# A change to a kernel

A Trainium2 kernel in raw Bass. Each change is traced through the code before it is run; then its result is given, and at the end why.

## The inputs

From the reference program:

~~~python
kernel_name = 'mk_conv_seq_d4_conv_nhwc256_ffa9a0'
~~~

The reference program's inputs, by name, type and shape:

~~~text
x: float32 [2, 64, 64, 256]
L0_conv_Wq: float32 [256, 256]
L0_conv_Wk: float32 [256, 256]
L0_conv_Wv1: float32 [256, 256]
L0_conv_Wv2: float32 [256, 256]
L0_conv_Wo: float32 [256, 256]
L0_conv_ln_agg_g: float32 [256]
L0_conv_ln_agg_b: float32 [256]
L0_conv_W1: float32 [256, 512]
L0_conv_b1: float32 [512]
L0_conv_W2: float32 [512, 256]
L0_conv_b2: float32 [256]
L0_conv_ln_out_g: float32 [256]
L0_conv_ln_out_b: float32 [256]
L1_conv_ln_gamma: float32 [256]
L1_conv_ln_beta: float32 [256]
L1_conv_w_q: float32 [256, 256]
L1_conv_b_q: float32 [256]
L1_conv_w_k: float32 [256, 256]
L1_conv_b_k: float32 [256]
L1_conv_w_v: float32 [256, 256]
L1_conv_b_v: float32 [256]
L1_conv_w_p: float32 [256, 256]
L1_conv_b_p: float32 [256]
L2_conv_Wq: float32 [256, 256]
L2_conv_Wk: float32 [256, 256]
L2_conv_Wv1: float32 [256, 256]
L2_conv_Wv2: float32 [256, 256]
L2_conv_Wo: float32 [256, 256]
L2_conv_ln_agg_g: float32 [256]
L2_conv_ln_agg_b: float32 [256]
L2_conv_W1: float32 [256, 512]
L2_conv_b1: float32 [512]
L2_conv_W2: float32 [512, 256]
L2_conv_b2: float32 [256]
L2_conv_ln_out_g: float32 [256]
L2_conv_ln_out_b: float32 [256]
L3_conv_kernel: float32 [3, 3, 256]
~~~

## The kernel

This version passes the check below. Parts that the changes do not touch are left out, as marked.

~~~python
from contextlib import ExitStack
import numpy as np
import concourse.bass as bass
from concourse import mybir
F32 = mybir.dt.float32
F32R = mybir.dt.float32r
ALU = mybir.AluOpType
ACT = mybir.ActivationFunctionType
AX_X = mybir.AxisListType.X
AX_XY = mybir.AxisListType.XY
P = 128
B, N, E, H = 2, 64, 256, 8
D = E // H
KC = E // P
# ... lines 15 to 17 left out
BANK = 512
PAIRS = N // 2
# ... lines 20 to 23 left out
CH = E // 2
# ... lines 25 to 27 left out
TOK = N * N
KT = TOK // P
CHUNK = TOK // BANK
class Step:
    def __init__(self, half, odd, per=2):
        self.half, self.odd, self.per = half, odd, per
    def __add__(self, k):
        return Step(self.half, self.odd + k, self.per)
    def __sub__(self, k):
        return self + -k
    @property
    def slot(self):
        return self.odd % 2
    @property
    def pair(self):
        return self.half + self.odd // 2
    @property
    def number(self):
        return self.half * self.per + self.odd
CREDIT = 96
def after(step, per=1, nth=None):
    return step.number * per + (per if nth is None else nth) + CREDIT
def slot_after(step, dmas=1):
    return (step.pair + 1) * (16 * dmas) + CREDIT
# ... lines 52 to 54 left out
    for sem in quarter(sems, n):
        eng.sem_inc(sem, CREDIT)
def clear_share(eng, sems, n):
    for sem in quarter(sems, n):
        eng.sem_clear(sem)
def credit(nc, sems):
    with nc.Block() as block:
        @block.gpsimd
        def _(pool):
            credit_share(pool, sems, 0)
        @block.vector
        def _(dve):
            credit_share(dve, sems, 1)
        @block.scalar
        def _(act):
            credit_share(act, sems, 2)
        @block.sync
        def _(sp):
            credit_share(sp, sems, 3)
# ... lines 74 to 76 left out
        def _(pool):
            clear_share(pool, sems, 0)
        @block.vector
        def _(dve):
            clear_share(dve, sems, 1)
        @block.scalar
        def _(act):
            clear_share(act, sems, 2)
        @block.sync
        def _(sp):
            clear_share(sp, sems, 3)
def settle(eng, sem):
    eng.sem_inc(sem, 1)
# ... lines 90 to 102 left out
def triangle_layer(nc, consts, x, w, out, name):
    with ExitStack() as ctx:
        def sb(what, shape):
            return ctx.enter_context(nc.sbuf_tensor(f"{name}_{what}", shape, F32))
        def sem(what):
            return ctx.enter_context(nc.semaphore(f"{name}_{what}"))
        psum = ctx.enter_context(nc.psum_tensor(f"{name}_psum", [P, 8, BANK], F32))
        eye = consts["eye"][:, :]
# ... lines 111 to 121 left out
        def part(n):
# ... lines 123 to 150 left out
        out_toks = out.rearrange("b (s i) j c -> b s (i j) c", i=2)
        weights_in, b1_mm, b1_made, b_made = (sem(k) for k in ("weights_in", "b1_mm", "b1_made", "b_made"))
# ... lines 153 to 163 left out
        s = {k: sem(k) for k in names}
        with nc.Block() as block:
            @block.gpsimd
            def _(pool):
                credit_share(pool, s.values(), 0)
            @block.scalar
            def _(act):
                credit_share(act, s.values(), 1)
            @block.sync
            def _(sp):
                credit_share(sp, s.values(), 2)
            @block.vector
            def _(dve):
                credit_share(dve, s.values(), 3)
        rows_in, cols_in = (s["rows_in0"], s["rows_in1"]), (s["cols_in0"], s["cols_in1"])
        with nc.Fori(0, B) as b:
# ... lines 180 to 189 left out
            with nc.Block() as block:
# ... lines 191 to 194 left out
                def _(sp):
                    def load(g, i):
                        sp.wait_ge(s["xT_mm"], after(g - 2))
                        for t in range(2):
                            sp.dma_start(x_row[g.slot][:, t, :],
                                         x_toks[bass.ds(b, 1), bass.ds(i * 2 + t, 1)].rearrange("a s p c -> p (a s c)")
                                         ).then_inc(rows_in[g.slot], 16)
                            for j in range(2):
                                sp.dma_start(x_col[g.slot][N * j:N * j + N, t, :],
                                             x_cols[bass.ds(b, 1), bass.ds(i * 2 + t, 1), j].rearrange("a s r c -> r (a s c)")
                                             ).then_inc(cols_in[g.slot], 16)
                    def load_weights(sp):
# ... lines 207 to 209 left out
                        for g in range(4):
                            for h in range(2):
                                rows = slice(32 * g + 16 * h, 32 * g + 16 * h + 16)
                                sp.dma_start(wo[rows, :, :], wo_rows[g, h]).then_inc(weights_in, 16)
                        for dst, src in ((agg_g, w["ln_agg_g"]), (agg_b, w["ln_agg_b"]), (b1, w["b1"]), (b2, w["b2"])):
                            sp.dma_start(dst[:, :], src.rearrange("(k p) -> p k", p=P), allow_slow_non_contiguous=True).then_inc(weights_in, 16)
# ... lines 216 to 229 left out
                def _(pe):
                    def body(g, where):
                        nxt = g + 1
                        if where is None or g.odd < GROUPS - 1:
                            pe.wait_ge(rows_in[nxt.slot], slot_after(nxt, 2))
                            pe.wait_ge(cols_in[nxt.slot], slot_after(nxt, 4))
# ... lines 236 to 242 left out
                            mm.then_inc(s["xT_mm"], 1)
# ... lines 244 to 250 left out
                        if where is None or g.odd < GROUPS - 1:
                            if where is None:
                                pe.wait_ge(s["qkv_in"], (b + 1) * 48 + CREDIT)
# ... lines 254 to 265 left out
                        if where is not None:
# ... lines 267 to 269 left out
                            for l in range(4):
                                for r in range(R):
                                    for t in range(2):
                                        rows = slice(D * r, D * r + D)
# ... lines 274 to 280 left out
                def _(act):
                    def body(g, where):
                        nxt = g + 1
                        if where is None or g.odd < GROUPS - 1:
                            act.wait_ge(s["xT_mm"], after(nxt))
                            act.wait_ge(s["qk_mm"], after(nxt - 1))
                            nc.scalar.activation(rowT[:, :, :], psum[:, t_bank[0], :].rearrange("p (k n) -> p k n", k=KC),
                                                 ACT.Copy).then_inc(s["rowT_copy"], 1)
                        if where is not None:
                            i, u = where
                            act.wait_ge(s["v2_mm"], after(g))
                            for odd in range(2):
                                of = v2_psum[N * odd:N * odd + N, :, :].rearrange("p a (k h m) -> p h k m a", h=2, m=64)
                                for h in range(2):
                                    rows = slice(N * h, N * h + N)
                                    to = v2[rows, :, bass.ds((i * 2 + u) * 4, 4)].rearrange(
# ... lines 297 to 299 left out
                        if where is None or g.odd < GROUPS - 1:
                            act.wait_ge(s["qk_mm"], after(nxt))
                            act.wait_ge(s["scores_mm"], after(nxt - 2))
                            nc.scalar.activation(kT[nxt.slot][:, :, :],
                                                 psum[:, qk_bank[1], :].rearrange("p (t n) -> p t n", t=2),
                                                 ACT.Copy).then_inc(s["kT_copy"], 1)
# ... lines 306 to 312 left out
                def _(dve):
                    def body(g, where):
                        nxt = g + 1
                        if where is None or g.odd < GROUPS - 1:
                            dve.wait_ge(s["xT_mm"], after(nxt))
# ... lines 318 to 354 left out
            A, OW, T, V, Y, X, Z = (0, 1), 2, 3, 4, 5, 6, 7
# ... lines 356 to 375 left out
            def single_steps(eng, body):
                first = b * PAIRS
# ... lines 378 to 395 left out
            with nc.Block() as block:
                @block.sync
                def _(sp):
# ... lines 399 to 406 left out
                    def store(m, i):
                        sp.wait_ge(s["out_ready"], after(m))
                        sp.dma_start(out_toks[bass.ds(b, 1), bass.ds(i, 1)].rearrange("a s p c -> p (a s c)"),
                                     on).then_inc(s["out_stored"], 16)
# ... lines 411 to 428 left out
                def _(pe):
                    def unit(n, u):
# ... lines 431 to 443 left out
                        row, first = channels_of(u)
                        for at_ in range(CU):
                            c = first + at_
                            to, g = ((c // 64) * 2 + row) * N, c % 4
                            at_diag = (row * CH + c) * 32
                            mm = nc.tensor.matmul(psum[32 * g:32 * g + 32, OW, to:to + N],
                                                  v1_diag[:, at_diag:at_diag + 32], src[:, at_ * N:at_ * N + N],
                                                  start=(u == 0 and at_ < 4), stop=(u == NU - 1 and at_ >= CU - 4),
                                                  skip_group_check=True)
# ... lines 453 to 531 left out
                def _(act):
                    def body(n, prep, units, dense, last, i):
# ... lines 534 to 557 left out
                        if prep:
                            act.wait_ge(s["pairT_mm"], after(nxt))
                            act.wait_ge(s["v1_mm"], after(nxt - 1))
                            nc.scalar.activation(x_pairT, psum[:, V, 0:E], ACT.Copy).then_inc(s["pairT_copy"], 1)
# ... lines 562 to 585 left out
                        if prep:
                            act.wait_ge(s["v1_mm"], after(nxt))
                            act.wait_ge(s["v1_diag_zero"], b + 1 + CREDIT)
                            act.wait_ge(s["unit_mm"], after(nxt - 1, NU, LAST_FIRST_ROW + 1))
                            put_v1(0).then_inc(s["v1_low"], 1)
                        if units:
                            act.wait_ge(s["unit_mm"], after(n, NU))
                            act.wait_ge(s["wo_mm"], after(n - 1))
                            nc.scalar.activation(o_sb, psum[:, OW, 0:E].rearrange("p (k n) -> p k n", k=REGIONS),
                                                 ACT.Copy).then_inc(s["o_copy"], 1)
# ... lines 596 to 598 left out
                    def put_v1(row):
                        of = psum[N * row:N * row + N, V, E:2 * E].rearrange("p (k h q g) -> p h k q g", h=2, q=16, g=4)
                        for h in range(2):
                            first = v1_diag[N * h:N * h + N, CH * 32 * row + 16 * h:]
                            to = bass.AP(first.tensor, first.offset,
# ... lines 604 to 608 left out
                def _(dve):
                    def unit(n, k):
# ... lines 611 to 615 left out
                        nc.vector.tensor_tensor(prod_d[k % 2].rearrange("p (d j) -> p d j", d=CU), v2[:, c:c + CU, :],
                                                psum[:, A[n.slot], head * N:(head + 1) * N].unsqueeze(1).to_broadcast([P, CU, N]),
                                                ALU.mult).then_inc(s["d_ready"], 1)
                    def body(n, prep, units, dense, last, i):
                        nxt, prv, old = n + 1, n - 1, n - 2
                        if isinstance(i, int) and i == -1:
                            nc.vector.memset(psum[:, X, E:E + 8], 1.0).then_inc(s["small_set"], 1)
                            nc.vector.memset(eps, EPS_TRI).then_inc(s["small_set"], 1)
                            dve.wait_ge(s["small_set"], b * 2 + 2 + CREDIT)
# ... lines 625 to 627 left out
                        if dense:
# ... lines 629 to 631 left out
                            nc.vector.tensor_tensor(h0, h0, x_res, ALU.add).then_inc(s["h0_ready"], 1)
# ... lines 633 to 661 left out
                        if dense or last:
# ... lines 663 to 665 left out
                            nc.vector.scalar_tensor_tensor(tmp1, var_of, EPS_TRI, near, ALU.add, ALU.mult).then_inc(s["rstd"], 1)
                            dve.wait_ge(s["rstd"], after_root(n, 2))
                            nc.vector.scalar_tensor_tensor(tmp2, tmp1, -0.5, near, ALU.mult, ALU.mult).then_inc(s["rstd"], 1)
# ... lines 669 to 671 left out
                            nc.vector.scalar_tensor_tensor(rstd, tmp2, 1.5, near, ALU.add, ALU.mult).then_inc(s["rstd"], 1)
                            dve.wait_ge(s["rstd"], after_root(n, 4))
                            nc.vector.scalar_tensor_tensor(shift, mean_of, -1.0, rstd, ALU.mult, ALU.mult).then_inc(s["rstd"], 1)
# ... lines 675 to 679 left out
                    nc.vector.tensor_tensor(agg_b[:, :], agg_b[:, :], b2[:, :], ALU.add).then_inc(b_made, 1)
# ... lines 681 to 684 left out
                def _(pool):
                    def unit(n, k):
# ... lines 687 to 691 left out
                        nc.gpsimd.tensor_tensor(prod_p[k % 2].rearrange("p (d j) -> p d j", d=CU), v2[:, c:c + CU, :],
                                                a_sb[n.slot][:, h * N:(h + 1) * N].unsqueeze(1).to_broadcast([P, CU, N]),
                                                ALU.mult).then_inc(s["p_ready"], 1)
                    def body(n, prep, units, dense, last, i):
                        old = n - 2
                        if isinstance(i, int) and i == -1:
                            nc.gpsimd.memset(v1_diag, 0.0).then_inc(s["v1_diag_zero"], 1)
                        if units:
                            for u in range(0, 6):
                                unit(n, u)
                        if last:
                            pool.wait_ge(s["on_ready"], after(old))
                            nc.gpsimd.tensor_tensor(on, on, out_g[:, :], ALU.mult).then_inc(s["scaled"], 1)
                            pool.wait_ge(s["scaled"], after(old))
                            nc.gpsimd.tensor_tensor(on, on, out_b[:, :], ALU.add
                                                    ).then_inc(s["out_ready"], 1)
                    pair_steps(pool, body)
        clear(nc, [weights_in, b1_mm, b1_made, b_made, *s.values()])
def global_layer(nc, consts, x, w, xn_dram, q_dram, out):
    G = TOK // BANK
    T4 = BANK // P
    PT_SLOTS = 4
    scale = float(np.float32(E) ** np.float32(-0.5))
    with ExitStack() as ctx:
        def sb(what, shape, dtype=F32):
            return ctx.enter_context(nc.sbuf_tensor(f"global_{what}", shape, dtype))
        def sem(what):
            return ctx.enter_context(nc.semaphore(f"global_{what}"))
        psum = ctx.enter_context(nc.psum_tensor("global_psum", [P, 8, BANK], F32))
        eye = consts["eye"][:, :]
# ... lines 722 to 732 left out
        def part(n):
            at[0] += n
            return work[:, at[0] - n:at[0]]
        x_in = [part(T4 * E).rearrange("p (t c) -> p t c", t=T4) for _ in range(2)]
# ... lines 737 to 744 left out
        rows = [part(TOK) for _ in range(2)]
# ... lines 746 to 754 left out
        toks = x.rearrange("b (g i) j c -> b g (i j) c", g=G)
# ... lines 756 to 758 left out
        weights_in, wvT_mm, wvT_copy, bv_wide, fold_mm, fold_copy, bp_total = (
            sem(k) for k in ("weights_in", "wvT_mm", "wvT_copy", "bv_wide", "fold_mm", "fold_copy", "bp_total"))
# ... lines 761 to 767 left out
        s = {k: sem(k) for k in names}
        with nc.Block() as block:
            @block.sync
            def _(sp):
                n = 0
                for dst, src in ((wq, w["w_q"]), (wk, w["w_k"]), (wv, w["w_v"]), (wp, w["w_p"])):
                    sp.dma_start(dst[:, :, :], src.rearrange("(k p) n -> p k n", p=P)).then_inc(weights_in, 16)
                    n += 1
                for dst, src in ((bq, w["b_q"]), (bk, w["b_k"]), (bv, w["b_v"])):
                    sp.dma_start(dst[:, :], src.rearrange("(k p) -> p k", p=P), allow_slow_non_contiguous=True).then_inc(weights_in, 16)
                    n += 1
                for dst, src in ((gamma, w["ln_gamma"]), (beta, w["ln_beta"]), (bp, w["b_p"])):
                    sp.dma_start(dst[:, :], src.rearrange("(a n) -> a n", a=1).to_broadcast([P, E])).then_inc(weights_in, 16)
                    n += 1
                sp.wait_ge(weights_in, 16 * n)
# ... lines 783 to 801 left out
            def _(pool):
                credit_share(pool, s.values(), 0)
                credit_share(pool, s.values(), 1)
            @block.scalar
            def _(act):
                credit_share(act, s.values(), 2)
                credit_share(act, s.values(), 3)
            @block.vector
            def _(dve):
                dve.wait_ge(weights_in, 16 * WEIGHTS)
                nc.vector.tensor_copy(bv_rows[:, :, 0:P], bv[:, :].unsqueeze(2).to_broadcast([P, KC, P])).then_inc(bv_wide, 1)
                dve.wait_ge(wvT_mm, 1)
                nc.vector.tensor_copy(wvT[:, :, 0:E], psum[:, 0, :].rearrange("p (m c) -> p m c", m=KC)).then_inc(wvT_copy, 1)
                dve.wait_ge(fold_mm, 1)
                nc.vector.tensor_copy(wv[:, :, :], psum[:, 1, :].rearrange("p (k n) -> p k n", k=KC)).then_inc(fold_copy, 1)
                nc.vector.tensor_tensor(bp[:, :], bp[:, :], psum[:, 2, 0:E], ALU.add).then_inc(bp_total, 1)
                dve.wait_ge(fold_copy, 1)
                dve.wait_ge(bp_total, 1)
        x_loaded, xn_stored, q_stored = ((s[k + "0"], s[k + "1"]) for k in ("x_in", "xn_out", "q_out"))
        qT_loaded, res_loaded, y_stored = ((s[k + "0"], s[k + "1"]) for k in ("qT_in", "res_in", "y_out"))
        with nc.Fori(0, B) as b:
# ... lines 823 to 831 left out
            with nc.Block() as block:
                @block.sync
                def _(sp):
                    def load(g, i):
                        sp.wait_ge(s["centred"], after(g - 2, T4))
                        sp.dma_start(x_in[g.slot], toks[bass.ds(b, 1), bass.ds(i, 1)].rearrange("a g (t p) c -> p (a g t) c", p=P)
                                     ).then_inc(x_loaded[g.slot], 16)
                    def store(g, i):
                        sp.wait_ge(s["xn_ready"], after(g))
                        sp.dma_start(xn_toks[bass.ds(b, 1), bass.ds(i, 1)].rearrange("a g (t p) c -> p (a g t) c", p=P),
                                     xn[g.slot]).then_inc(xn_stored[g.slot], 16)
                        sp.wait_ge(s["q_copy"], after(g, KC))
                        for k in range(KC):
                            sp.dma_start(q_dram[bass.ds(b, 1), k, :, bass.ds(i * BANK, BANK)].rearrange("a p n -> p (a n)"),
                                         qT_out[g.slot][:, k, :]).then_inc(q_stored[g.slot], 16)
# ... lines 847 to 855 left out
                    for g in (G - 2, G - 1):
                        sp.wait_ge(xn_stored[g % 2], slot_after(Step(half, g)))
                        settle(sp, s["sp_settled"])
                        sp.wait_ge(q_stored[g % 2], slot_after(Step(half, g), KC))
                    settle(sp, s["sp_settled"])
                @block.vector
                def _(dve):
                    def norm(g):
                        dve.wait_ge(x_loaded[g.slot], slot_after(g))
# ... lines 865 to 874 left out
                        nc.vector.tensor_scalar(variance, mv.rearrange("p (t a) -> p t a", a=2)[:, :, 1], EPS_GLOBAL, None,
                                                ALU.add).then_inc(s["variance"], 1)
# ... lines 877 to 879 left out
                        for t in range(T4):
                            nc.vector.tensor_scalar(centred[:, t, :], x_in[g.slot][:, t, :], mv[:, 2 * t:2 * t + 1],
                                                    rstd[:, t:t + 1], ALU.subtract, ALU.mult).then_inc(s["centred"], 1)
                    def body(g, i, norms, ahead, now):
                        if norms:
                            norm(g + 2)
                        if now:
                            keys, tiles = bass.ds(i * BANK, BANK), bass.ds(i * T4, T4)
                            dve.wait_ge(s["k_sum"], after(g, KC))
                            high_part(nc.vector, k_high[:, :, keys], k_sum).then_inc(s["k_high"], 1)
                            dve.wait_ge(s["v_mm"], after(g))
                            v_psum = psum[:, 6:8, :].rearrange("p a (t c) -> p (a t) c", c=E)
                            high_part(nc.vector, v_high[:, tiles, :], v_psum).then_inc(s["v_high"], 1)
                            dve.wait_ge(s["v_high"], after(g))
                            nc.vector.tensor_tensor(v_low[:, tiles, :], v_psum, v_high[:, tiles, :].bitcast(F32), ALU.subtract
                                                    ).then_inc(s["v_low"], 1)
                    group_steps(dve, body)
                @block.gpsimd
                def _(pool):
                    def body(g, i, low):
                        pool.wait_ge(s["centred"], after(g, T4))
                        pool.wait_ge(xn_stored[(g - 2).slot], slot_after(g - 2))
                        pool.wait_ge(s["xT_mm"], after(g - 2))
                        nc.gpsimd.tensor_tensor(xn[g.slot], centred, gamma[:, :].unsqueeze(1).to_broadcast([P, T4, E]),
                                                ALU.mult).then_inc(s["scaled"], 1)
                        pool.wait_ge(s["scaled"], after(g))
                        nc.gpsimd.tensor_tensor(xn[g.slot], xn[g.slot], beta[:, :].unsqueeze(1).to_broadcast([P, T4, E]),
                                                ALU.add).then_inc(s["xn_ready"], 1)
                        if low:
                            split(g - 2, i - 2)
# ... lines 910 to 923 left out
                def _(pe):
# ... lines 925 to 930 left out
                    def body(g, i, norms, ahead, now):
# ... lines 932 to 937 left out
                        if ahead:
# ... lines 939 to 943 left out
                            mm.then_inc(s["xT_mm"], 1)
# ... lines 945 to 954 left out
                def _(act):
                    def body(g, i, norms, ahead, now):
                        if now:
                            act.wait_ge(s["q_mm"], after(g))
                            act.wait_ge(q_stored[(g - 2).slot], slot_after(g - 2, KC))
# ... lines 960 to 971 left out
                        if ahead:
                            act.wait_ge(s["xT_mm"], after(g + 1))
                            act.wait_ge(s["v_mm"], after(g - 1))
                            for k in range(KC):
                                nc.scalar.activation(xnT[(g + 1).slot][:, k, :], psum[:, k, :], ACT.Copy).then_inc(s["xT_copy"], 1)
# ... lines 977 to 991 left out
            with nc.Block() as block:
                @block.sync
                def _(sp):
                    def load(m, i):
                        sp.wait_ge(s["q_low"], after(m - 2))
                        sp.dma_start(qT[m.slot], q_dram[bass.ds(b, 1), :, :, bass.ds(i * P, P)].rearrange("a k p n -> p (a k) n")
                                     ).then_inc(qT_loaded[m.slot], 16)
# ... lines 999 to 1002 left out
                    def store(m, i):
                        sp.wait_ge(s["y_ready"], after(m))
                        sp.dma_start(out_tiles[bass.ds(b, 1), bass.ds(i, 1)].rearrange("a s p c -> p (a s c)"),
                                     y[m.slot]).then_inc(y_stored[m.slot], 16)
                    half = b * HALF
                    for m in range(2):
                        load(Step(half, m), m)
                        load_res(Step(half, m), m)
                    load(Step(half, 2), 2)
                    with sp.Fori(0, HALF - 2) as i:
                        for u in range(2):
                            load(Step(half + i, 3 + u), i * 2 + 3 + u)
                            load_res(Step(half + i, 2 + u), i * 2 + 2 + u)
                            store(Step(half + i, u), i * 2 + u)
                    for m in range(KT - 4, KT):
                        if m + 3 < KT:
                            load(Step(half, m + 3), m + 3)
                        if m + 2 < KT:
                            load_res(Step(half, m + 2), m + 2)
                        store(Step(half, m), m)
                    for m in (KT - 2, KT - 1):
                        sp.wait_ge(y_stored[m % 2], slot_after(Step(half, m)))
                    settle(sp, s["sp_settled"])
                @block.tensor
                def _(pe):
                    def body(n, scores, probs, dense, i):
                        nxt, prv = n + 1, n - 1
                        def run(what, c):
                            if what == "S" and scores:
# ... lines 1032 to 1037 left out
                                keys = slice(c * BANK, (c + 1) * BANK)
                                for k in range(KC):
                                    for at_, (q_part, k_part) in enumerate(((q_high, k_high), (q_high, k_low), (q_low, k_high))):
# ... lines 1041 to 1043 left out
                            if what == "T" and probs:
# ... lines 1045 to 1049 left out
                                for t in range(T4):
                                    mm = nc.tensor.transpose(psum[:, TB[c % 2], t * P:t * P + P],
                                                             rows[n.slot][:, c * BANK + t * P:c * BANK + (t + 1) * P], eye)
                                mm.then_inc(s["pT_mm"], 1)
                            if what == "V" and probs:
# ... lines 1055 to 1057 left out
                                for t in range(T4):
                                    kt = c * T4 + t
                                    nc.tensor.matmul(psum[:, O[n.slot], :],
                                                     pT_high[:, c % PT_SLOTS, t * P:t * P + P], v_parts[:, kt, :],
                                                     start=(kt == 0), stop=False, skip_group_check=True)
                                    mm = nc.tensor.matmul(psum[:, O[n.slot], 0:E],
                                                          pT_low[:, c % PT_SLOTS, t * P:t * P + P], v_high[:, kt, :],
                                                          start=False, stop=(kt == KT - 1), skip_group_check=True)
                                mm.then_inc(s["pv_mm"], 1)
                        for at_, op in enumerate(ORDER):
# ... lines 1068 to 1070 left out
                def _(act):
                    def body(n, scores, probs, dense, i):
                        nxt, prv = n + 1, n - 1
                        for c in range(CHUNK):
                            if scores:
# ... lines 1076 to 1078 left out
                                nc.scalar.activation(rows[nxt.slot][:, c * BANK:(c + 1) * BANK], psum[:, SB[c % 2], :],
                                                     ACT.Copy).then_inc(s["scores_copy"], 1)
                        if scores:
                            act.wait_ge(s["neg_max"], after(nxt))
                            for e in range(EXPS):
                                part_ = rows[nxt.slot][:, e * (TOK // EXPS):(e + 1) * (TOK // EXPS)]
                                nc.scalar.activation(part_, part_, ACT.Exp, bias=neg_max[nxt.slot], scale=scale,
# ... lines 1086 to 1088 left out
                def _(dve):
                    def split_q(m):
                        dve.wait_ge(qT_loaded[m.slot], slot_after(m))
# ... lines 1092 to 1096 left out
                    def body(n, scores, probs, dense, i):
                        nxt, prv = n + 1, n - 1
                        if isinstance(i, int) and i == -1:
                            split_q(n + 1)
                        if not isinstance(i, int) or i + 2 < KT:
                            split_q(n + 2)
                        if dense:
# ... lines 1104 to 1106 left out
                            dve.wait_ge(y_stored[(prv - 2).slot], slot_after(prv - 2))
                            nc.vector.scalar_tensor_tensor(y[prv.slot], psum[:, O[prv.slot], 0:E], inv[prv.slot], xn_bp[prv.slot],
                                                           ALU.mult, ALU.add).then_inc(s["y_part"], 1)
                            dve.wait_ge(s["y_part"], after(prv))
                            nc.vector.scalar_tensor_tensor(y[prv.slot], psum[:, O[prv.slot], E:2 * E], inv[prv.slot], y[prv.slot],
                                                           ALU.mult, ALU.add).then_inc(s["y_ready"], 1)
                        for at_, op in enumerate(ORDER):
                            what, c = op[0], int(op[1:])
                            if what == "S" and scores:
                                dve.wait_ge(s["scores_copy"], after(nxt, CHUNK, c + 1))
                                nc.vector.tensor_reduce(maxima[:, c:c + 1], rows[nxt.slot][:, c * BANK:(c + 1) * BANK],
                                                        AX_X, ALU.max).then_inc(s["chunk_max"], 1)
                                if c == CHUNK - 1:
# ... lines 1120 to 1122 left out
                                    nc.vector.tensor_scalar(neg_max[nxt.slot], row_max, -scale, None, ALU.mult
# ... lines 1124 to 1128 left out
                                else:
                                    dve.wait_ge(s["pv_mm"], after(n - 1, CHUNK, CHUNK + c - PT_SLOTS + 1))
                                high_part(nc.vector, pT_high[:, c % PT_SLOTS, :], psum[:, TB[c % 2], :]
                                          ).then_inc(s["pT_high"], 1)
                                dve.wait_ge(s["pT_high"], after(n, CHUNK, c + 1))
                                nc.vector.tensor_tensor(pT_low[:, c % PT_SLOTS, :], psum[:, TB[c % 2], :],
                                                        pT_high[:, c % PT_SLOTS, :].bitcast(F32), ALU.subtract
                                                        ).then_inc(s["pT_copy"], 1)
                        if probs:
                            dve.wait_ge(s["exp_ready"], after(n, EXPS))
                            nc.vector.tensor_reduce(total, sums[n.slot], AX_X, ALU.add).then_inc(s["inv_ready"], 1)
                            dve.wait_ge(s["inv_ready"], after(n))
                            nc.vector.reciprocal(inv[n.slot], total).then_inc(s["total"], 1)
                    tile_steps(dve, body)
                @block.gpsimd
                def _(pool):
                    with pool.Fori(0, HALF) as i:
                        for u in range(2):
                            m = Step(b * HALF + i, u)
                            pool.wait_ge(res_loaded[m.slot], slot_after(m))
                            pool.wait_ge(s["y_ready"], after(m - 1 - u))
                            nc.gpsimd.tensor_tensor(xn_bp[m.slot], xn_in[m.slot], bp[:, :], ALU.add
                                                    ).then_inc(s["res_ready"], 1)
        clear(nc, [weights_in, wvT_mm, wvT_copy, bv_wide, fold_mm, fold_copy, bp_total, *s.values()])
# ... lines 1153 to 1158 stand in the diff
        def sem(what):
            return ctx.enter_context(nc.semaphore(f"conv_{what}"))
# ... lines 1161 to 1298 stand in the diff
    with ExitStack() as ctx:
        consts = {k: ctx.enter_context(nc.sbuf_tensor(k, shape, F32))
                  for k, shape in (("eye", [P, P]),)}
        consts_in = ctx.enter_context(nc.semaphore("consts_in"))
        with nc.Block() as block:
            @block.sync
            def _(sp):
                sp.dma_start(consts["eye"][:, :], ident[:, P:2 * P]).then_inc(consts_in, 16)
                sp.wait_ge(consts_in, 16)
        triangle_layer(nc, consts, x, l0, x1, "tri0")
        global_layer(nc, consts, x1, l1, xn, q_dram, x2)
        triangle_layer(nc, consts, x2, l2, x3, "tri2")
        conv_layer(nc, consts, x3, taps, out)
_TRI = ("Wq", "Wk", "Wv1", "Wv2", "Wo", "ln_agg_g", "ln_agg_b", "W1", "b1", "W2", "b2", "ln_out_g", "ln_out_b")
_GLOBAL = ("ln_gamma", "ln_beta", "w_q", "b_q", "w_k", "b_k", "w_v", "b_v", "w_p", "b_p")
def kernel(**inputs):
    import concourse.bacc as bacc
    from concourse.bass_utils import run_bass_kernel_spmd
    nc = bacc.Bacc("TRN2", target_bir_lowering=False, num_devices=1)
    arrays = {f"in_{k}": np.ascontiguousarray(v) for k, v in inputs.items()}
    ident = np.zeros((P, 3 * P), np.float32)
    ident[:, P:2 * P] = np.eye(P, dtype=np.float32)
    pick = np.zeros((P, 62), np.float32)
# ... lines 1322 to 1325 left out
    out = nc.dram_tensor("out", (B, N, N, E), F32, kind="ExternalOutput").ap()
# ... lines 1327 to 1329 left out
~~~

## The check

Each version is built for the chip and then run in the instruction-level simulator with its race detector on. The run must end, and the outputs must be finite and agree with the reference within bounds. A version can fail by a data race, a semaphore race, a deadlock, NaN or inf, wrong values, a read of memory that it has not written, or a refusal by the build. The simulator fills memory that was never written with NaN and refuses most reads of bytes that still belong to an earlier tile.

## Change 1, to the kernel above

~~~diff
--- before.py
+++ after.py
@@ -1153,6 +1153,11 @@
 def conv_layer(nc, consts, x, taps, out):
     G = N // 8
     NP = N + 2
+    GROUPS_ALL = B * G
+    X_SLOTS = 4
+    TAPS = [(dy, dx) for dy in range(3) for dx in range(3) if (dy, dx) != (1, 1)]
+    SUMS, PROD, DIAG = TAPS[:4], TAPS[4:6], TAPS[6:]
+    NS, NPR, NPS = len(SUMS) * KC, len(PROD) * KC, len(PROD) * KC
     with ExitStack() as ctx:
         def sb(what, shape):
             return ctx.enter_context(nc.sbuf_tensor(f"conv_{what}", shape, F32))
@@ -1161,138 +1166,151 @@
         psum = ctx.enter_context(nc.psum_tensor("conv_psum", [P, 8, BANK], F32))
         eye = consts["eye"][:, :]
         tap = sb("tap", [P, KC, 9])
-        image = sb("image", [P, KC, NP * NP])
-        x_in = [sb(f"x_in{k}", [P, 4, E]) for k in range(2)]
+        diag = sb("diag", [P, KC, len(DIAG), P])
+        image = [sb(f"image{b}", [P, KC, NP * NP]) for b in range(B)]
+        x_in = [sb(f"x_in{k}", [P, 4, E]) for k in range(X_SLOTS)]
+        prod = [sb(f"prod{k}", [P, len(PROD), KC, BANK]) for k in range(2)]
+        part = [sb(f"part{k}", [P, KC, BANK]) for k in range(2)]
         acc = [sb(f"acc{k}", [P, KC, BANK]) for k in range(2)]
-        prod = [sb(f"prod{k}", [P, 2, KC, BANK]) for k in range(2)]
         tile = [sb(f"tile{k}", [P, 4, E]) for k in range(2)]
-        img = image[:, :, :].rearrange("p k (r c) -> p k r c", c=NP)
-        names = ("taps_in", "cleared", "x_in0", "x_in1", "xT_mm", "image_copy", "summed", "products", "back_mm", "back_copy", "out0", "out1", "sp_settled")
-        s = {k: sem(k) for k in names}
-        credit(nc, s.values())
-        x_loaded, stored = (s["x_in0"], s["x_in1"]), (s["out0"], s["out1"])
+        img = [im[:, :, :].rearrange("p k (r c) -> p k r c", c=NP) for im in image]
+        taps_in, cleared, diag_made, xT_mm, image_copy, products, parts, summed, back_mm, back_copy, stored = (
+            sem(k) for k in ("taps_in", "cleared", "diag_made", "xT_mm", "image_copy", "products", "parts", "summed",
+                             "back_mm", "back_copy", "stored"))
+        x_loaded = [sem(f"x_in{k}") for k in range(X_SLOTS)]
         toks = x.rearrange("b (g i) j c -> b g (i j) c", g=G)
         out_toks = out.rearrange("b (g i) j c -> b g (i j) c", g=G)
+        def window(g, k, dy, dx):
+            return img[g // G][:, k, (g % G) * 8 + dy:(g % G) * 8 + dy + 8, dx:dx + N]
+        def rows(of):
+            return of.rearrange("p (r c) -> p r c", c=N)
+        def rows_ready(g):
+            return (g + 1 if g % G == G - 1 else g + 2) * KC
         with nc.Block() as block:
             @block.sync
             def _(sp):
+                def load(g):
+                    if g >= X_SLOTS:
+                        sp.wait_ge(xT_mm, g - X_SLOTS + 1)
+                    sp.dma_start(x_in[g % X_SLOTS][:, :, :], toks[g // G, g % G].rearrange("(t p) c -> p t c", p=P)
+                                 ).then_inc(x_loaded[g % X_SLOTS], 16)
+                for g in range(2):
+                    load(g)
                 for k in range(KC):
-                    sp.dma_start(tap[:, k, :], taps.rearrange("a b (k p) -> k p (a b)", p=P)[k], allow_slow_non_contiguous=True).then_inc(s["taps_in"], 16)
-                sp.wait_ge(s["taps_in"], 16 * KC + CREDIT)
+                    sp.dma_start(tap[:, k, :], taps.rearrange("a b (k p) -> k p (a b)", p=P)[k], allow_slow_non_contiguous=True).then_inc(taps_in, 16)
+                for g in range(2, X_SLOTS):
+                    load(g)
+                for g in range(GROUPS_ALL):
+                    if g + X_SLOTS < GROUPS_ALL:
+                        load(g + X_SLOTS)
+                    sp.wait_ge(back_copy, g + 1)
+                    sp.dma_start(out_toks[g // G, g % G].rearrange("(t p) c -> p t c", p=P), tile[g % 2][:, :, :]).then_inc(stored, 16)
+                sp.wait_ge(stored, GROUPS_ALL * 16)
+            @block.tensor
+            def _(pe):
+                def into_image(g):
+                    pe.wait_ge(x_loaded[g % X_SLOTS], (g // X_SLOTS + 1) * 16)
+                    if g >= 2:
+                        pe.wait_ge(image_copy, (g - 1) * KC)
+                    for k in range(KC):
+                        for t in range(4):
+                            mm = nc.tensor.transpose(psum[:, 2 * (g % 2) + k, t * P:t * P + P], x_in[g % X_SLOTS][:, t, k * P:k * P + P], eye)
+                    mm.then_inc(xT_mm, 1)
+                def back(g):
+                    if g >= 2:
+                        pe.wait_ge(back_copy, g - 1)
+                    if g == 0:
+                        pe.wait_ge(diag_made, KC * len(DIAG))
+                    pe.wait_ge(image_copy, rows_ready(g))
+                    pe.wait_ge(summed, (g + 1) * NS)
+                    for t in range(4):
+                        for k in range(KC):
+                            to = psum[:, 4 + 2 * (g % 2) + t // 2, (t % 2) * E + k * P:(t % 2) * E + k * P + P]
+                            nc.tensor.transpose(to, acc[g % 2][:, k, t * P:t * P + P], eye)
+                            for q, (dy, dx) in enumerate(DIAG):
+                                first = (g % G) * 8 + 2 * t + dy
+                                mm = nc.tensor.matmul(to, img[g // G][:, k, first:first + 2, dx:dx + N], diag[:, k, q, :],
+                                                      start=False, stop=(q == len(DIAG) - 1), skip_group_check=True)
+                    mm.then_inc(back_mm, 1)
+                for g in range(3):
+                    into_image(g)
+                for g in range(GROUPS_ALL):
+                    if g + 3 < GROUPS_ALL:
+                        into_image(g + 3)
+                    back(g)
+            @block.scalar
+            def _(act):
+                def into_image(g):
+                    act.wait_ge(xT_mm, g + 1)
+                    for k in range(KC):
+                        nc.scalar.activation(window(g, k, 1, 1), rows(psum[:, 2 * (g % 2) + k, :]), ACT.Copy).then_inc(image_copy, 1)
+                def multiply(g):
+                    act.wait_ge(image_copy, rows_ready(g))
+                    if g >= 2:
+                        act.wait_ge(parts, (g - 1) * NPS)
+                    for q, (dy, dx) in enumerate(PROD):
+                        for k in range(KC):
+                            nc.scalar.activation(rows(prod[g % 2][:, q, k, :]), window(g, k, dy, dx), ACT.Copy,
+                                                 scale=tap[:, k, dy * 3 + dx:dy * 3 + dx + 1]).then_inc(products, 1)
+                def send(g):
+                    act.wait_ge(back_mm, g + 1)
+                    if g >= 2:
+                        act.wait_ge(stored, (g - 1) * 16)
+                    nc.scalar.activation(tile[g % 2][:, :, :].rearrange("p t c -> p (t c)"),
+                                         psum[:, 4 + 2 * (g % 2):6 + 2 * (g % 2), :].rearrange("p a n -> p (a n)"), ACT.Copy
+                                         ).then_inc(back_copy, 1)
+                act.wait_ge(cleared, B * 4)
+                for g in range(2):
+                    into_image(g)
+                act.wait_ge(taps_in, 16 * KC)
+                multiply(0)
+                into_image(2)
+                multiply(1)
+                for k in range(KC):
+                    for q, (dy, dx) in enumerate(DIAG):
+                        nc.scalar.activation(diag[:, k, q, :], eye, ACT.Copy, scale=tap[:, k, dy * 3 + dx:dy * 3 + dx + 1]
+                                             ).then_inc(diag_made, 1)
+                for g in range(GROUPS_ALL):
+                    if g + 3 < GROUPS_ALL:
+                        into_image(g + 3)
+                    if g + 2 < GROUPS_ALL:
+                        multiply(g + 2)
+                    if g >= 1:
+                        send(g - 1)
+                send(GROUPS_ALL - 1)
             @block.gpsimd
             def _(pool):
-                nc.gpsimd.memset(image[:, 0, :], 0.0).then_inc(s["cleared"], 1)
+                for g in range(GROUPS_ALL):
+                    for k in range(KC):
+                        pool.wait_ge(products, g * NPR + k + 1)
+                        if g >= 2:
+                            pool.wait_ge(summed, (g - 2) * NS + k + 1)
+                        nc.gpsimd.tensor_tensor(rows(part[g % 2][:, k, :]), rows(prod[g % 2][:, 0, k, :]), window(g, k, 1, 1), ALU.add
+                                                ).then_inc(parts, 1)
+                    for k in range(KC):
+                        pool.wait_ge(products, g * NPR + KC + k + 1)
+                        pool.wait_ge(parts, g * NPS + k + 1)
+                        nc.gpsimd.tensor_tensor(part[g % 2][:, k, :], part[g % 2][:, k, :], prod[g % 2][:, 1, k, :], ALU.add
+                                                ).then_inc(parts, 1)
             @block.vector
             def _(dve):
-                nc.vector.memset(image[:, 1, :], 0.0).then_inc(s["cleared"], 1)
-                dve.wait_ge(s["cleared"], 2 + CREDIT)
-        TAPS = [(dy, dx) for dy in range(3) for dx in range(3) if (dy, dx) != (1, 1)]
-        PROD = TAPS[-2:]
-        SUMS = TAPS[:-2]
-        NS, NPR = len(SUMS) * KC, len(PROD) * KC
-        with nc.Fori(0, B) as b:
-            half = b * (G // 2)
-            def steps(eng, body):
-                for g in range(-2, 2):
-                    body(Step(half, g), g, True, g >= 0)
-                with eng.Fori(0, G // 2 - 2) as i:
-                    for u in range(2):
-                        body(Step(half + i, 2 + u), i * 2 + 2 + u, True, True)
-                for g in (G - 2, G - 1):
-                    body(Step(half, g), g, False, True)
-            with nc.Block() as block:
-                @block.sync
-                def _(sp):
-                    def load(g, i):
-                        sp.wait_ge(s["xT_mm"], after(g - 2))
-                        sp.dma_start(x_in[g.slot][:, :, :], toks[bass.ds(b, 1), bass.ds(i, 1)].rearrange("a g (t p) c -> p (a g t) c", p=P)
-                                     ).then_inc(x_loaded[g.slot], 16)
-                    def store(g, i):
-                        sp.wait_ge(s["back_copy"], after(g))
-                        sp.dma_start(out_toks[bass.ds(b, 1), bass.ds(i, 1)].rearrange("a g (t p) c -> p (a g t) c", p=P),
-                                     tile[g.slot][:, :, :]).then_inc(stored[g.slot], 16)
-                    for g in range(4):
-                        load(Step(half, g), g)
-                    with sp.Fori(0, G // 2 - 2) as i:
-                        for u in range(2):
-                            load(Step(half + i, 4 + u), i * 2 + 4 + u)
-                            store(Step(half + i, u), i * 2 + u)
-                    for g in range(G - 4, G):
-                        store(Step(half, g), g)
-                    for g in (G - 2, G - 1):
-                        sp.wait_ge(stored[g % 2], slot_after(Step(half, g)))
-                    settle(sp, s["sp_settled"])
-                @block.tensor
-                def _(pe):
-                    def body(g, i, ahead, now):
-                        nxt = g + 2
-                        if ahead:
-                            pe.wait_ge(x_loaded[nxt.slot], slot_after(nxt))
-                            pe.wait_ge(s["image_copy"], after(nxt - 2, KC))
-                            for k in range(KC):
-                                for t in range(4):
-                                    mm = nc.tensor.transpose(psum[:, 2 * nxt.slot + k, t * P:t * P + P],
-                                                             x_in[nxt.slot][:, t, k * P:k * P + P], eye)
-                            mm.then_inc(s["xT_mm"], 1)
-                        if now:
-                            pe.wait_ge(s["back_copy"], after(g - 2))
-                            pe.wait_ge(s["products"], after(g, NPR))
-                            pe.wait_ge(s["summed"], after(g, NS))
-                            for t in range(4):
-                                for k in range(KC):
-                                    to = psum[:, 4 + 2 * g.slot + t // 2, (t % 2) * E + k * P:(t % 2) * E + k * P + P]
-                                    for q in range(len(PROD)):
-                                        nc.tensor.matmul(to, prod[g.slot][:, q, k, t * P:t * P + P], eye, start=(q == 0), stop=False)
-                                    mm = nc.tensor.matmul(to, acc[g.slot][:, k, t * P:t * P + P], eye, start=False, stop=True)
-                            mm.then_inc(s["back_mm"], 1)
-                    steps(pe, body)
-                def rows_in(g, i):
-                    return after(g, KC) if isinstance(i, int) and i == G - 1 else after(g + 1, KC)
-                @block.scalar
-                def _(act):
-                    def body(g, i, ahead, now):
-                        if now:
-                            act.wait_ge(s["image_copy"], rows_in(g, i))
-                            act.wait_ge(s["back_mm"], after(g - 2))
-                            for q, (dy, dx) in enumerate(PROD):
-                                for k in range(KC):
-                                    nc.scalar.activation(prod[g.slot][:, q, k, :].rearrange("p (r c) -> p r c", c=N),
-                                                         img[:, k, bass.ds(i * 8 + dy, 8), dx:dx + N], ACT.Copy,
-                                                         scale=tap[:, k, dy * 3 + dx:dy * 3 + dx + 1]).then_inc(s["products"], 1)
-                        if ahead:
-                            nxt = g + 2
-                            act.wait_ge(s["xT_mm"], after(nxt))
-                            for k in range(KC):
-                                nc.scalar.activation(img[:, k, bass.ds((i + 2) * 8 + 1, 8), 1:N + 1],
-                                                     psum[:, 2 * nxt.slot + k, :].rearrange("p (r c) -> p r c", c=N), ACT.Copy
-                                                     ).then_inc(s["image_copy"], 1)
-                        if now and (not isinstance(i, int) or i > 0):
-                            send(g - 1)
-                    def send(g):
-                        act.wait_ge(s["back_mm"], after(g))
-                        act.wait_ge(stored[g.slot], slot_after(g - 2))
-                        nc.scalar.activation(tile[g.slot][:, :, :].rearrange("p t c -> p (t c)"),
-                                             psum[:, 4 + 2 * g.slot:6 + 2 * g.slot, :].rearrange("p a n -> p (a n)"), ACT.Copy
-                                             ).then_inc(s["back_copy"], 1)
-                    steps(act, body)
-                    send(Step(half, G - 1))
-                @block.vector
-                def _(dve):
-                    def body(g, i, ahead, now):
-                        if now:
-                            dve.wait_ge(s["image_copy"], rows_in(g, i))
-                            dve.wait_ge(s["back_mm"], after(g - 2))
-                            for a, (dy, dx) in enumerate(SUMS):
-                                for k in range(KC):
-                                    to = acc[g.slot][:, k, :].rearrange("p (r c) -> p r c", c=N)
-                                    plus = img[:, k, bass.ds(i * 8 + 1, 8), 1:N + 1] if a == 0 else to
-                                    if a:
-                                        dve.wait_ge(s["summed"], after(g, NS, (a - 1) * KC + k + 1))
-                                    nc.vector.scalar_tensor_tensor(
-                                        out=to, in0=img[:, k, bass.ds(i * 8 + dy, 8), dx:dx + N],
-                                        scalar=tap[:, k, dy * 3 + dx:dy * 3 + dx + 1], in1=plus,
-                                        op0=ALU.mult, op1=ALU.add).then_inc(s["summed"], 1)
-                    steps(dve, body)
+                for im in img:
+                    for edge in (im[:, :, 0, :], im[:, :, NP - 1, :], im[:, :, :, 0], im[:, :, :, NP - 1]):
+                        nc.vector.memset(edge, 0.0).then_inc(cleared, 1)
+                dve.wait_ge(taps_in, 16 * KC)
+                for g in range(GROUPS_ALL):
+                    dve.wait_ge(image_copy, rows_ready(g))
+                    if g >= 2:
+                        dve.wait_ge(back_mm, g - 1)
+                    for a, (dy, dx) in enumerate(SUMS):
+                        for k in range(KC):
+                            if a:
+                                dve.wait_ge(summed, g * NS + (a - 1) * KC + k + 1)
+                            else:
+                                dve.wait_ge(parts, g * NPS + KC + k + 1)
+                            nc.vector.scalar_tensor_tensor(
+                                out=rows(acc[g % 2][:, k, :]), in0=window(g, k, dy, dx), scalar=tap[:, k, dy * 3 + dx:dy * 3 + dx + 1],
+                                in1=rows((acc if a else part)[g % 2][:, k, :]), op0=ALU.mult, op1=ALU.add).then_inc(summed, 1)
 def conv_seq_kernel(nc, x, l0, l1, l2, taps, ident, pick, out):
     x1, x2, x3, xn = (nc.dram_tensor(k, (B, N, N, E), F32).ap() for k in ("x1", "x2", "x3", "xn"))
     q_dram = nc.dram_tensor("qT", (B, KC, P, TOK), F32).ap()
~~~

### Trace

1. Hunks in order.
 - Constants: GROUPS_ALL = 2*8 = 16, X_SLOTS = 4, taps split 4/2/2, NS = 8, NPR = NPS = 4.
 - SBUF: two images, `diag`, four `x_in`, and `part`; `prod`, `acc` and `tile` stay at two slots.
 - Semaphores: the credited set goes; there are fifteen plain ones. `x_in0..3` are per slot, while `stored` replaces `out0`/`out1`.
 - Fori over B becomes a Python unroll in one Block.
 - SP: loads, taps, stores. PE: `into_image` (banks 0-3) and `back` (banks 4-7). ACT: image copies, products, `diag`, `send`. Pool: `part`. DVE: edge memsets and `acc`.

2. Space per partition: images 2*34848 = 69696, `diag` 2048, `x_in` 16384, `prod` 16384, `part`, `acc` and `tile` 8192 each, plus small tensors. That is about 127 KiB against roughly 208 KiB usable.

3. Loads: can one slot's count be met by the wrong DMA? Load 4 goes to slot 0 after `xT_mm >= 1`. PE raised that after waiting `x_loaded[0] >= 16`, so load 0 had fully landed. Load 12 follows group 8 in the same way and is waited on at 64. Each slot has one load in flight. `taps_in` is waited on at 32, the total of its two DMAs, so no partial mix can satisfy it.

4. Image banks: `into_image(2)` reuses banks 0-1 after `image_copy >= 2`, which is group 0's two copies. `into_image(15)` waits for 28, groups 0..13. Each copy on ACT waits `xT_mm, g + 1`. The PSUM reuse is ordered.

5. Image contents: the edges are memset by DVE (8 increments) and ACT waits `cleared, B * 4` = 8 before its first copy. The edge memsets overlap at the corners on one engine, with the same value 0.0; ScalarE and VectorE queues are strict FIFO, so the writes follow that queue and all eight are counted before any reader. `rows_ready(0)` = 4 covers groups 0 and 1; `rows_ready(7)` = 16 covers 0..7, after which row 65 is an edge; `rows_ready(15)` = 32. Interior cells are all written before the reads.

6. Products and parts: `multiply(2)` reuses `prod[0]` after `parts >= 4`, all of group 0's pool work. Pool at g=2 waits `summed >= k + 1`, DVE's a=0 read of `part[0]` plane k. The second add waits `parts, g * NPS + k + 1`, its own first add. DVE's first tap waits `g * NPS + KC + k + 1`, the second add. Pool reads the image centre without a direct wait, but `products` comes from ACT instructions issued behind ACT's `image_copy` wait, which closes it.

7. `acc`: DVE g=2 waits `back_mm >= 1`, so PE has read `acc[0]`. Later taps wait on `summed` at the exact index of the same plane. For g=15 the wait is 14. PE waits `summed, (g + 1) * NS`. No gap.

8. `back` accumulation: does a transpose followed by `start=False` matmuls add? Within one region the transpose writes first, then two matmuls. The Trainium skill's PSUM page says an fp32 transpose sets the written bits, and that a start clears bits for the bank but not its data. A later region's transpose therefore clears bits of regions already finished. The product is image[c, token]*tap[c] by the diagonal, with tokens on output partitions and channels on columns, so it agrees with the transposed `acc`. `diag_made >= 4` covers all four diagonals.

9. Deadlock: PE's `into_image(3)` needs `image_copy >= 4`, made before ACT's loop. `back(2)` needs `back_copy >= 1`, `send(0)` in ACT's trip 1; that trip waits for `into_image(4)`, which PE issues after `back(0)`. ACT's trip 14 does `multiply` none, `send(13)`; the last `send(15)` follows. SP's `load(g + 4)` waits for `xT_mm >= g + 1` and, from g = 1, stands behind SP's wait for `back_copy >= g`. No cycle appears.

10. Stores: `send(g)` rewrites `tile[g % 2]` after `act.wait_ge(stored, (g - 1) * 16)`. Who can raise `stored` before that wait passes? For g=2 the threshold is 16 and the intended event is store 0. SP issues store 0 after `back_copy >= 1`, then a load, then store 1 after `back_copy >= 2`. Nothing between the two waits on `stored`. ACT's `send(1)` carries no `stored` wait (g < 2), so store 1 may be issued and in flight when `send(2)` waits.

11. Does the SP queue order their completion? The DMA page of the Trainium skill says it does not: engines finish independently, completion is not FIFO per issuing engine, and two DMAs in flight on one semaphore can jointly fill a count. So 8 from store 0 and 8 from store 1 can make 16 while store 0 still reads `tile[0]`, which `send(2)` then overwrites. The removed `out0`/`out1` pair kept each slot's count separate.

12. The middle and the end repeat it: at g=8 the threshold is 112, with stores 6 and 7 both possibly in flight; at g=15 it is 224, with stores 13 and 14. Only SP's last wait, 256, is a total that requires all stores.

13. Weighing: operands, space, deadlock and written memory close. The single `stored` counter is the one fault, present from `send(2)` on. It is both a wait that different increments can meet and, as a consequence, a possible overwrite of `tile`; the wait itself is met first. The forecast is a semaphore race on `stored`.

Verdict before the run: it fails with a semaphore race (chance of passing: 12 in 100).

### Result

The version was refused by the build.

~~~text
AssertionError: matmul: the stationary operand (lhsT) lowers to [[8712, 128], [66, 2], [1, 64]], which must be a [K, M] pattern with exactly one free dimension (got 3 dims including the partition dim); slice or rearrange lhsT so its free dims merge (the compiler back end: "RHS AP can only have one free dimension")
  line 1329, in conv_seq_kernel: conv_layer(nc, consts, x3, taps, out)
  line 1209, in conv_layer: @block.tensor
  line 1240, in _: back(g)
  line 1232, in back: mm = nc.tensor.matmul(to, img[g // G][:, k, first:first + 2, dx:dx + N], diag[:, k, q, :],
~~~

## Trying a fix

The build refuses the `lhsT` on line 1232, in `back`. `img[g // G][:, k, first:first + 2, dx:dx + N]` takes 64 of a row's 66 columns from two rows. It lowers to `[66, 2], [1, 64]`, two free dims that cannot merge, while the stationary operand may have one. The change introduced this direct image operand; the trace's step 8 checked only its product. One repair is 64-column stationary operands: one image row each, into output partitions `N * r` to `N * r + N`. Swapping operands would transpose the result. No other printed tensor call of the new layer has this shape. Behind it stands the fault of steps 10 and 11: `send(2)` waits for 16 on `stored` while stores 0 and 1 may both be in flight. A semaphore per `tile` slot, waited on at `(g // 2) * 16`, supplies the missing separation.

~~~diff
--- before.py
+++ after.py
@@ -1175,8 +1175,9 @@
         tile = [sb(f"tile{k}", [P, 4, E]) for k in range(2)]
         img = [im[:, :, :].rearrange("p k (r c) -> p k r c", c=NP) for im in image]
-        taps_in, cleared, diag_made, xT_mm, image_copy, products, parts, summed, back_mm, back_copy, stored = (
+        taps_in, cleared, diag_made, xT_mm, image_copy, products, parts, summed, back_mm, back_copy = (
             sem(k) for k in ("taps_in", "cleared", "diag_made", "xT_mm", "image_copy", "products", "parts", "summed",
-                             "back_mm", "back_copy", "stored"))
+                             "back_mm", "back_copy"))
         x_loaded = [sem(f"x_in{k}") for k in range(X_SLOTS)]
+        stored = [sem(f"out{k}") for k in range(2)]
         toks = x.rearrange("b (g i) j c -> b g (i j) c", g=G)
         out_toks = out.rearrange("b (g i) j c -> b g (i j) c", g=G)
@@ -1205,6 +1206,7 @@
                         load(g + X_SLOTS)
                     sp.wait_ge(back_copy, g + 1)
-                    sp.dma_start(out_toks[g // G, g % G].rearrange("(t p) c -> p t c", p=P), tile[g % 2][:, :, :]).then_inc(stored, 16)
-                sp.wait_ge(stored, GROUPS_ALL * 16)
+                    sp.dma_start(out_toks[g // G, g % G].rearrange("(t p) c -> p t c", p=P), tile[g % 2][:, :, :]).then_inc(stored[g % 2], 16)
+                for k in range(2):
+                    sp.wait_ge(stored[k], GROUPS_ALL // 2 * 16)
             @block.tensor
             def _(pe):
@@ -1230,6 +1232,8 @@
                             for q, (dy, dx) in enumerate(DIAG):
                                 first = (g % G) * 8 + 2 * t + dy
-                                mm = nc.tensor.matmul(to, img[g // G][:, k, first:first + 2, dx:dx + N], diag[:, k, q, :],
-                                                      start=False, stop=(q == len(DIAG) - 1), skip_group_check=True)
+                                for r in range(2):
+                                    mm = nc.tensor.matmul(to[N * r:N * r + N, :], img[g // G][:, k, first + r, dx:dx + N],
+                                                          diag[:, k, q, :], start=False, stop=(q == len(DIAG) - 1),
+                                                          skip_group_check=True)
                     mm.then_inc(back_mm, 1)
                 for g in range(3):
@@ -1256,5 +1260,5 @@
                     act.wait_ge(back_mm, g + 1)
                     if g >= 2:
-                        act.wait_ge(stored, (g - 1) * 16)
+                        act.wait_ge(stored[g % 2], (g // 2) * 16)
                     nc.scalar.activation(tile[g % 2][:, :, :].rearrange("p t c -> p (t c)"),
                                          psum[:, 4 + 2 * (g % 2):6 + 2 * (g % 2), :].rearrange("p a n -> p (a n)"), ACT.Copy
~~~

Each stationary operand is now 64 contiguous columns, and the two outputs tile the 128 partitions that the transpose wrote, so both halves accumulate. At most one store per semaphore is in flight: `send(2)` waits for 16, `send(15)` for 112, and the last waits are 128 each. One more semaphore is used and no more space. Remaining risks are the transpose as first write of an accumulation and the edge memsets overlapping at corners; passing is somewhat likelier than not. Chance of passing: 71 in 100.

The patched version failed with a data race.

~~~text
RaceCondition: Single-core race (core 0)
WRITE(conv_image0) without proper synchronization with prior op WRITE(conv_image0) which is DVE instruction #5505, but this WRITE is only synchronized with DVE instructions through #5504.
Prior Instruction I-14902 : DVE Memset out=[dt.float32@conv_image0_set:[[8712, 128], [4356, 2], [1, 66]]] mode=Const constant=0  update:S[conv_cleared]++1
Current Instruction I-14904 : DVE Memset out=[dt.float32@conv_image0_set:[[8712, 128], [66, 132]]] mode=Const constant=0  update:S[conv_cleared]++1
~~~

### A second try, on top of the first

The first fault is gone: the build accepts the one-row operands. The run shows another that it hid, a data race at the image's corners. Both writes of `conv_image0` are memsets in the edge loop. The current one, `[66, 132]`, covers a whole column: 66 rows in each of two planes. The prior one covers a whole row, `[4356, 2], [1, 66]`; two instruction numbers before the current I-14904, it is likely row 0. Row 0 and column 0 share a corner cell, and no wait stands between them: the current write is ordered only through #5504, the prior is #5505. Step 5 let queue order suffice. The edge loop of the change brought this in, and it repeats for row 65, the other column and the second image. One repair is to give each cell one writer: both columns keep to rows 1 to 64.

~~~diff
--- before.py
+++ after.py
@@ -1300,5 +1300,5 @@
             def _(dve):
                 for im in img:
-                    for edge in (im[:, :, 0, :], im[:, :, NP - 1, :], im[:, :, :, 0], im[:, :, :, NP - 1]):
+                    for edge in (im[:, :, 0, :], im[:, :, NP - 1, :], im[:, :, 1:NP - 1, 0], im[:, :, 1:NP - 1, NP - 1]):
                         nc.vector.memset(edge, 0.0).then_inc(cleared, 1)
                 dve.wait_ge(taps_in, 16 * KC)
~~~

The four edges of an image are now disjoint, yet still cover its whole border: two rows of 66 cells and two columns of 64. There are still eight memsets, so `cleared, B * 4` stays right and no cell is left unwritten. The two row memsets interleave across planes and drew no complaint, so strided neighbours should not either. Among what remains untested is the sum in `back`, a transpose followed by half-height matmuls; passing is likely. Chance of passing: 82 in 100.

The patched version passed the check.

The pass confirms that one-row operands with half-height outputs, added onto the transposed `acc`, give right values, and that disjoint edge memsets end the corner race; the patched version was not run on a chip. The patches cure both faults; the only wait added is on SP, whose single last wait on `stored` becomes one per slot. All of the change's plan stays, though each `DIAG` tap now takes two matmuls per `t` and `k`. No run tested the `stored` hunk alone, so the runs do not show its need. No further place shows.

## Why change 1 failed

The deciding rule is one free dimension for the stationary operand. It comes from the message, which quotes the compiler back end. Before the change these lines were protected because the slices of `prod` and `acc` passed as lhsT were contiguous.

The second fault has its own rule: for the check, two VectorE writes of the same bytes need a wait or an explicit drain between them even though they are on one engine, and the queue's order does not supply it. That comes from the race message. The removed code filled plane 0 on Pool and plane 1 on DVE, so its memsets shared no cell. Both corner writes store 0.0, so their order cannot change the value left there.

On a chip. The build refuses this version, so no program exists and nothing reaches a chip.

The trace in hindsight. Step 8 went wrong. It checked the start flags and the arithmetic of the image slice against `diag`, but never wrote out that operand's pattern. Step 13 then said "operands, space, deadlock and written memory close", which no step had shown for the operands. It also called the `stored` counter "the one fault", though the operand and the corner writes were faults as well. Steps and counts would have shown the two free dims before the run. The ranking was also off, since a refusal by the build comes before any race in the simulator.

Step 5 went wrong too. It saw the memsets overlap at the corners and let the strict FIFO order stand in for a wait, which the race detector does not accept.

Steps 10 to 12 hold: two stores could be in flight on the single `stored`, so `act.wait_ge(stored, (g - 1) * 16)` could be met by a mix. No run showed that fault by itself. The patched version does not have it, as it counts per slot with `stored[g % 2]` and waits `(g // 2) * 16`. Step 9 skips `send(14)`, issued in ACT's trip 15 before `send(15)`; its conclusion is unaffected.

To carry over. When a change feeds a matmul a stationary operand sliced from a padded image, write out its steps and counts: rows whose pitch exceeds the width taken do not merge, and this build refuses an lhsT with more than one free dimension. When it clears only the image's edges, give each corner one writer or put a wait or an explicit drain between its two writers: the check wants one between VectorE's overlapping writes even though they are on one engine.
